# A change to a kernel

A Trainium2 kernel in raw Bass. Each change is traced through the code before it is run; then its result is given, and at the end why.

## The inputs

From the reference program:

~~~python
kernel_name = 'mk_prb_d2_jaxref_r4_862a79'
~~~

The reference program's inputs, by name, type and shape:

~~~text
L0_attn_x: float32 [2, 2048, 256]
L0_attn_Wqa: float32 [256, 64]
L0_attn_Wqb: float32 [64, 256]
L0_attn_Wkva: float32 [256, 32]
L0_attn_Wkvb: float32 [32, 128]
L0_attn_Wout: float32 [256, 256]
L0_attn_bout: float32 [256]
L0_ffn_Wg: float32 [256, 8]
L0_ffn_W_in: float32 [8, 256, 1024]
L0_ffn_W_out: float32 [8, 512, 256]
L1_attn_key_param: float32 [1, 32, 256]
L1_attn_Wq: float32 [256, 256]
L1_attn_bq: float32 [256]
L1_attn_Wk: float32 [256, 256]
L1_attn_bk: float32 [256]
L1_attn_Wv: float32 [256, 256]
L1_attn_bv: float32 [256]
L1_attn_Wo: float32 [256, 256]
L1_attn_bo: float32 [256]
L1_ffn_gate_w: float32 [8, 256]
L1_ffn_lb_bias: float32 [8]
L1_ffn_expert_gate_w: float32 [8, 128, 256]
L1_ffn_expert_up_w: float32 [8, 128, 256]
L1_ffn_expert_down_w: float32 [8, 256, 128]
L1_ffn_shared_gate_w: float32 [256, 256]
L1_ffn_shared_up_w: float32 [256, 256]
L1_ffn_shared_down_w: float32 [256, 256]
~~~

## The kernel

This version passes the check below. Parts that the changes do not touch are left out, as marked.

~~~python
from contextlib import ExitStack
import concourse.bass as bass
from concourse import mybir
F32 = mybir.dt.float32
BF16 = mybir.dt.bfloat16
U32 = mybir.dt.uint32
ALU = mybir.AluOpType
ACT = mybir.ActivationFunctionType
AX = mybir.AxisListType
P = 128
B, S, E = 2, 2048, 256
NT = B * S
TILES = NT // P
EC = E // P
CH = 512
NCH = NT // CH
TPC = CH // P
H, KVH, D = 16, 4, 16
QL, KVL = 64, 32
NX, TOPK, F = 8, 2, 512
# ... lines 21 to 25 left out
LAT = QL + KVL
COMB = LAT + NX
NEG = -1.0e30
PARTS = 3
VW = 32
RUNS = ((0, 3), (3, 2), (5, 1))
STACK = 6 * D
NQ = S // CH
QT = S // P
HEADS = B * H
class Steps:
    def __init__(self, eng, sem):
        self.eng, self.sem, self.n = eng, sem, 0
# ... lines 39 to 43 left out
def latents(nc, d, s):
    with ExitStack() as ctx:
        def sb(name, shape, dt=F32):
            return ctx.enter_context(nc.sbuf_tensor(name, shape, dt))
        def pb(name, shape, dt=F32):
            return ctx.enter_context(nc.psum_tensor(name, shape, dt))
        def sem(name):
            return ctx.enter_context(nc.semaphore("lat_" + name))
        ident = s["ident"]
# ... lines 53 to 82 left out
        pM = pb("pM", [P, 512])
# ... lines 84 to 118 left out
        def _(sp):
# ... lines 120 to 128 left out
            ):
                sp.dma_start(dst, src).then_inc(weights_in, 16)
            for u in range(2):
                sp.dma_start(x[u][:], x_rows[u]).then_inc(x_in[u], 16)
                sp.sem_inc(xn_out[u], 16)
                sp.sem_inc(v_out[u], 16)
                sp.sem_inc(parts_out[u], 16)
            def stores(j, more):
                for u in range(2):
# ... lines 138 to 145 left out
                    for k in range(PAIRS):
                        n, m = PAIRS * c + k, (PAIRS * u + k) % 2
                        sp.wait_ge(low_ready, 2 * n + 2)
                        rows = P if k < 2 else KVH * D
                        dst = d["q_parts"][:, k * P:(k + 1) * P] if k < 2 else d["k_parts"]
                        sp.dma_start(dst[:, :, bass.ds(c * CH, CH)].rearrange("a p n -> p a n"),
                                     parts[m][0:rows]).then_inc(parts_out[m], 16)
# ... lines 153 to 168 left out
        def _(act):
# ... lines 170 to 178 left out
            ):
                act.copy(dst, src).then_inc(swapped, 1)
            with act.Fori(0, ROUNDS) as j:
                for u in range(2):
# ... lines 183 to 186 left out
                    act.copy(xnT[u][:, 0], pT[:, 0]).then_inc(xnT_ready, 1)
                    act.copy(xnT[u][:, 1], pT[:, 1]).then_inc(xnT_ready, 1)
                    act.wait_ge(comb_made, c + 1)
                    act.copy(comb[u][:], pC[:]).then_inc(comb_ready, 1)
                    for k in range(PAIRS):
                        n, m = PAIRS * c + k, (PAIRS * u + k) % 2
                        rows = P if k < 2 else KVH * D
                        act.wait_ge(rot_ready, n + 1)
                        act.wait_ge(parts_out[m], 16 * (3 * j + (PAIRS * u + k) // 2 + 1))
                        act.copy(parts[m][0:rows, 0], rot[m][0:rows]).then_inc(high_ready, 1)
                        act.wait_ge(low_ready, 2 * n + 1)
                        act.copy(parts[m][0:rows, 1], rest[m][0:rows]).then_inc(high_ready, 1)
        @block.tensor
        def _(pe):
            pe.sem_inc(xnT_ready, 2)
            pe.sem_inc(comb_ready, 1)
            pe.sem_inc(vl_ready, 2)
            pe.sem_inc(pair_used, 4)
            pe.wait_ge(weights_in, 16 * 10)
            pe.wait_ge(swapped, 6)
            with pe.Fori(0, ROUNDS) as j:
                for u in range(2):
# ... lines 209 to 222 left out
                    for k in range(PAIRS):
                        n, m = PAIRS * c + k, (PAIRS * u + k) % 2
                        pe.wait_ge(pair_used, 2 * n + 2)
                        for a in range(2):
                            w = (wqb, wqb_swap)[a][:, k * P:(k + 1) * P] if k < 2 else (wk, wk_swap)[a][QL:LAT]
                            rows = slice(0, QL) if k < 2 else slice(QL, LAT)
                            dst = pR[m][0:P if k < 2 else KVH * D, a]
                            ins = pe.matmul(dst, w, comb[u][rows, :], start=True, stop=True)
                        ins.then_inc(pair_made, 1)
                        if k == 0:
                            for t in range(TPC):
                                cols = slice(t * P, (t + 1) * P)
# ... lines 235 to 238 left out
        def _(dve):
            for u in range(2):
                dve.memset(vtok[u][:], 0.0).then_inc(v_filled, 1)
                dve.wait_ge(v_filled, 2 * u + 1)
                dve.memset(vtok[u][:, :, :, D:D + 1], 1.0).then_inc(v_filled, 1)
            dve.wait_ge(v_filled, 4)
            dve.wait_ge(weights_in, 16 * 10)
            with dve.Fori(0, ROUNDS) as j:
                for u in range(2):
# ... lines 248 to 256 left out
                    dve.tensor_scalar(var_eps[:], mean_var[:, :, 1], LN_EPS, None, ALU.add).then_inc(var_ready, 1)
                    dve.wait_ge(std_ready, c + 1)
                    dve.reciprocal(rstd[:], std[:]).then_inc(rstd_ready, 1)
                    dve.wait_ge(rstd_ready, c + 1)
                    dve.wait_ge(xn_out[u], 16 * j + 16)
                    for t in range(TPC):
                        dve.tensor_scalar(xn[u][:, t], x[u][:, t], mean_var[:, t, 0:1], rstd[:, t:t + 1],
                                          ALU.subtract, ALU.mult).then_inc(xn_ready, 1)
                    for k in range(PAIRS):
                        n, m = PAIRS * c + k, (PAIRS * u + k) % 2
                        rows = P if k < 2 else KVH * D
                        at = bass.ds(c * CH, CH)
                        dve.wait_ge(pair_made, n + 1)
                        dve.tensor_tensor(by_cos[m][0:rows], pR[m][0:rows, 0], cos[0:rows, at],
                                          ALU.mult).then_inc(pair_used, 1)
                        dve.tensor_tensor(by_sin[m][0:rows], pR[m][0:rows, 1], sin[0:rows, at],
                                          ALU.mult).then_inc(pair_used, 1)
                        dve.wait_ge(pair_used, 2 * n + 6)
                        dve.tensor_tensor(rot[m][0:rows], by_cos[m][0:rows], by_sin[m][0:rows],
                                          ALU.add).then_inc(rot_ready, 1)
                        if k == 0:
# ... lines 278 to 281 left out
                            dve.tensor_copy(logits[:, bass.ds(c * TPC, TPC), :], pL).then_inc(vl_ready, 1)
                        dve.wait_ge(high_ready, 2 * n + 1)
                        dve.tensor_tensor(rest[m][0:rows], rot[m][0:rows], parts[m][0:rows, 0],
                                          ALU.subtract).then_inc(low_ready, 1)
                        dve.wait_ge(high_ready, 2 * n + 2)
                        dve.tensor_tensor(parts[m][0:rows, 2], rest[m][0:rows], parts[m][0:rows, 1],
                                          ALU.subtract).then_inc(low_ready, 1)
def routing(nc, d, s):
    with ExitStack() as ctx:
        def sb(name, shape, dt=F32):
            return ctx.enter_context(nc.sbuf_tensor("rt_" + name, shape, dt))
        def pb(name, shape, dt=F32):
            return ctx.enter_context(nc.psum_tensor("rt_" + name, shape, dt))
        def sem(name):
            return ctx.enter_context(nc.semaphore("rt_" + name))
# ... lines 297 to 313 left out
        before = sb("before", [P, TOPK * TILES, NX])
        ahead = sb("ahead", [P, TOPK * TILES, NX])
# ... lines 316 to 325 left out
        pB = pb("p_before", [P, TOPK * TILES * NX])
# ... lines 327 to 334 left out
        after = {}
# ... lines 336 to 345 left out
        def _(dve):
# ... lines 347 to 366 left out
            st.did(dve.tensor_reduce(total[:], exps[:], AX.X, ALU.add))
            st.all_done()
            st.did(dve.reciprocal(inv[:], total[:]))
            st.all_done()
            for k in range(TOPK):
                st.did(dve.tensor_tensor(prob[:, k], top_exp[:, k], inv[:], ALU.mult))
# ... lines 373 to 375 left out
            for e in range(NX):
                st.did(dve.tensor_tensor_scan(run_count[:, :, e], ones[:, 0:TOPK * TILES], tile_count[:, :, e],
                                              0.0, ALU.mult, ALU.add))
            st.all_done()
            st.did(dve.tensor_tensor(before[:], run_count[:], tile_count[:], ALU.subtract))
            st.all_done()
            st.did(dve.tensor_tensor(ahead[:], before[:], pB[:].rearrange("p (c e) -> p c e", e=NX), ALU.add))
            st.all_done()
            st.did(dve.tensor_tensor(before[:], ahead[:], chosen[:].rearrange("p k t e -> p (k t) e"), ALU.mult))
            st.all_done()
            st.did(dve.tensor_reduce(loc[:], before[:], AX.X, ALU.add))
# ... lines 387 to 389 left out
            st.did(dve.tensor_scalar(drop[:], loc[:], float(CAP), FAR, ALU.is_ge, ALU.mult))
            st.did(dve.scalar_tensor_tensor(slot[:], experts_flat, float(CAP), loc[:], ALU.mult, ALU.add))
            st.all_done()
            st.did(dve.tensor_scalar(slot_low[:], slot[:], float(SLOTS - 1), None, ALU.min))
            st.did(dve.tensor_tensor(slot_put[:], slot[:], drop[:], ALU.add))
            st.did(dve.tensor_tensor(kept[:], prob[:].rearrange("p k t -> p (k t)"), keep[:], ALU.mult))
# ... lines 396 to 398 left out
            st.did(dve.tensor_tensor(denom[:], kept[:, 0:TILES], kept[:, TILES:2 * TILES], ALU.add))
# ... lines 400 to 402 left out
            st.did(dve.reciprocal(inv_denom[:], denom_low[:]))
            st.all_done()
            for k in range(TOPK):
                st.did(dve.tensor_tensor(gates[:, k], kept[:, k * TILES:(k + 1) * TILES], inv_denom[:], ALU.mult))
        @block.scalar
        def _(act):
            act.wait_ge(dve_step, after["shifts"])
            act.activation(exps[:], shifted[:], ACT.Exp).then_inc(exp_ready, 1)
            act.activation(top_exp[:], top_shift[:], ACT.Exp).then_inc(exp_ready, 1)
        @block.tensor
        def _(pe):
            pe.wait_ge(consts_in, 32)
            pe.wait_ge(ones_ready, 1)
            pe.wait_ge(dve_step, after["chosen"])
            flat = chosen[:].rearrange("p k t e -> p (k t e)")
            pe.matmul(pB[:], below[:], flat, start=True, stop=True).then_inc(counted, 1)
            pe.matmul(pN[:], ones[:], flat, start=True, stop=True).then_inc(counted, 1)
def attention(nc, d, s):
    with ExitStack() as ctx:
        def sb(name, shape, dt=F32):
            return ctx.enter_context(nc.sbuf_tensor("at_" + name, shape, dt))
        def pb(name, shape, dt=F32):
            return ctx.enter_context(nc.psum_tensor("at_" + name, shape, dt))
# ... lines 426 to 432 stand in the diff
        qb = [sb(f"qb{u}", [STACK + MR, S], BF16) for u in range(2)]
        kb = [sb(f"kb{u}", [STACK + MR, S], BF16) for u in range(2)]
        vs = [sb(f"v{u}", [P, NQ, TPC, VW]) for u in range(2)]
        identb = sb("identb", [P, P], BF16)
        hide_f = sb("hide_f", [P, 2, P])
        hide = sb("hide", [P, 2, P], BF16)
        piece_max = sb("piece_max", [P, QT, NQ])
        neg_max = sb("neg_max", [P, QT])
        neg_rest = sb("neg_rest", [P, QT])
        max_parts = sb("max_parts", [P, 2, PARTS, QT // 2], BF16)
        max_rows = [sb(f"max_rows{i}", [PARTS * QT // 2, P], BF16) for i in range(2)]
        wt = [sb(f"wt{i}", [P, CH]) for i in range(NE_)]
        raw = [sb(f"raw{i}", [P, CH]) for i in range(2)]
        osum = sb("osum", [P, TPC, D + 1])
        oinv = sb("oinv", [P, TPC])
# ... lines 448 to 456 stand in the diff
        b_in = [sem(f"b_in{u}") for u in range(2)]
        max_in = [sem(f"max_in{i}") for i in range(2)]
# ... lines 459 to 466 stand in the diff
        o_ready = sem("o_ready")
        oT_made = sem("oT_made")
        o_step = sem("o_step")
        xrow_in = [sem(f"xrow_in{i}") for i in range(2)]
        put = [sem(f"put{i}") for i in range(2)]
        A = [(i, 512 * m, min(512, P * (i + 1) - 512 * m)) for i in range(QT) for m in range(i // 4 + 1)]
        Bp = [(j, kt, max(0, kt - 4 * j) * P) for j in range(NQ) for kt in range(4 * j + 4)]
        NPC = len(A)
        assert len(Bp) == NPC
# ... lines 476 to 481 stand in the diff
        def stack(dst, src, base, head, batch, q_side):
            for r, (g, n) in enumerate(RUNS):
                rows = dst[g * D:(g + n) * D, :]
                if q_side:
                    part = src[0:n, bass.ds(head * D, D), bass.ds(batch * S, S)].rearrange("a p n -> a p n")
# ... lines 487 to 494 stand in the diff
            for dst, src in ((hide_f[:, 0], d["c_hide_q"]), (hide_f[:, 1], d["c_hide_k"])):
                sp.dma_start(dst, src).then_inc(consts_in, 16)
            def load_a(n, u):
                wait(sp, a_made, NPC * (n - 1))
                for dst, src in (*stack(qa[u], d["q_parts"], 0, n % H, n // H, True),
                                 *stack(ka[u], d["k_parts"], 0, n % H // 4, n // H, False)):
                    sp.dma_start(dst, src).then_inc(a_in[u], 16)
            def load_b(n, u):
                wait(sp, wt_used, NPC * (n - 1))
                for dst, src in (*stack(qb[u], d["q_parts"], 0, n % H, n // H, True),
                                 *stack(kb[u], d["k_parts"], 0, n % H // 4, n // H, False)):
# ... lines 506 to 534 stand in the diff
                pool.memset(kb[u][STACK:STACK + MR], 1.0).then_inc(consts_ready, 1)
            for t in range(TILES):
                i = t % 2
                if t >= 2:
                    pool.wait_ge(put[i], 16 * TOPK * (t // 2))
                pool.dma_start(xrow[i][:], d["xn"][t * P:(t + 1) * P]).then_inc(xrow_in[i], 16)
                pool.wait_ge(xrow_in[i], 16 * (t // 2 + 1))
                for k in range(TOPK):
                    c = k * TILES + t
                    pool.indirect_dma_start(
                        out=d["buf"], out_offset=bass.IndirectOffsetOnAxis(ap=s["slot_put"][:, c:c + 1], axis=0),
                        in_=xrow[i][:], in_offset=None, bounds_check=SLOTS - 1, oob_is_err=False,
                    ).then_inc(put[i], 16)
            for i in range(2):
                pool.wait_ge(put[i], 16 * TOPK * (TILES // 2))
        @block.scalar
        def _(act):
# ... lines 552 to 607 stand in the diff
                if p == 0:
                    pe.wait_ge(b_in[u], 7 * 16 * (n // 2 + 1))
# ... lines 610 to 740 stand in the diff
            return ctx.enter_context(nc.sbuf_tensor("lw_" + name, shape, dt))
        def pb(name, shape, dt=F32):
            return ctx.enter_context(nc.psum_tensor("lw_" + name, shape, dt))
        def sem(name):
            return ctx.enter_context(nc.semaphore("lw_" + name))
        ident = s["ident"]
        gate_n = [sb(f"gate_n{i}", [P, E]) for i in range(2)]
        up_n = [sb(f"up_n{i}", [P, E]) for i in range(2)]
        down_n = [sb(f"down_n{i}", [P, EC, I1]) for i in range(2)]
        route_n = sb("route_n", [NX, E])
        pats = sb("pats", [NPAT, E])
# ... lines 752 to 759 left out
        diag_v = sb("diag_v", [P, 4, D])
# ... lines 761 to 768 left out
        pG = [pb(f"G{i}", [P, 2 * EC, I1]) for i in range(2)]
        pD = [pb(f"D{i}", [P, EC, P]) for i in range(2)]
        pS = pb("S", [P, EC, NPAT])
        pQ = pb("Q", [P, EC, E])
        pZ = pb("Z", [P, 512])
# ... lines 774 to 781 left out
        order = [("zeros", 1), ("diag_q", 1), ("bq_wide", 2), ("patsT", 1), ("wqT", 1), ("keysT", 2),
                 ("keysT4", 2), ("key_blocks", 2), ("values4", 1), ("values", 1), (("fold", 0), 1), (("fold", 1), 1),
# ... lines 784 to 792 left out
        def _(sp):
            for dst, src in (
# ... lines 795 to 797 left out
                (bv[:], d["bv"].rearrange("(o n) -> o n", o=1).to_broadcast([P, E])), (diag[:], d["c_diag"]),
                (diag_v[:], d["c_diag_v"]),
            ):
                sp.dma_start(dst, src, allow_slow_non_contiguous=True).then_inc(small_in, 16)
# ... lines 802 to 814 left out
        def _(pe):
# ... lines 816 to 848 left out
            for e in range(MLPS):
# ... lines 850 to 853 left out
                for k in range(EC):
                    cols = slice(k * P, (k + 1) * P)
# ... lines 856 to 862 left out
        def _(act):
            for e in range(MLPS):
                act.wait_ge(turned, 2 * e + 2)
                act.copy(s["gate_up"][:, e], pG[e % 2][:]).then_inc(kept, 1)
                act.copy(s["down"][:, e], pD[e % 2][:].rearrange("p k n -> p (k n)")).then_inc(kept, 1)
# ... lines 868 to 892 left out
            st.did(dve.tensor_tensor(s["values"][:], values4[:].rearrange("p (g n) -> p g n", g=4),
                                     diag_v[:].rearrange("p a n -> p (a n)").unsqueeze(1).to_broadcast([P, 4, 4 * D]),
                                     ALU.mult))
# ... lines 896 to 903 left out
def experts(nc, d, s):
    with ExitStack() as ctx:
        def sb(name, shape, dt=F32):
            return ctx.enter_context(nc.sbuf_tensor("ex_" + name, shape, dt))
        def pb(name, shape, dt=F32):
            return ctx.enter_context(nc.psum_tensor("ex_" + name, shape, dt))
        def sem(name):
            return ctx.enter_context(nc.semaphore("ex_" + name))
# ... lines 912 to 916 left out
        ident = s["ident"]
# ... lines 918 to 943 left out
        def wait(eng, sm, v):
            if not isinstance(v, int) or v > 0:
                eng.wait_ge(sm, v)
# ... lines 947 to 951 left out
        def _(sp):
# ... lines 953 to 956 left out
            def rows(m, i):
# ... lines 958 to 962 left out
            def round_(j, more):
                for i in range(PAIR):
                    m = PAIR * j + i
                    if i < PAIR - 2 or more:
                        rows(m + 2, i % 2)
                    store(m, i % 2)
                    if i == 0:
                        if not (isinstance(j, int) and j == 0):
                            weights(2 * j + 1, 1)
                    if i == PER and more:
                        weights(2 * j + 2, 0)
# ... lines 974 to 984 left out
        def _(pe):
            def turn(m, i):
                pe.wait_ge(x_loaded[i], 16 * (m // 2 + 1))
                wait(pe, xT_ready, m)
                for t in range(RT):
                    for k in range(EC):
                        ins = pe.transpose(pXT[:, k, t * P:(t + 1) * P], x[i][:, t, k * P:(k + 1) * P], ident[:])
                ins.then_inc(xT_made, 1)
            def hidden(m, i, w, f):
                wait(pe, h_ready, FC * m + f - 3)
                for a in range(2):
                    for k in range(EC):
                        cols = slice(a * F + f * P, a * F + (f + 1) * P)
# ... lines 998 to 1008 left out
            def round_(j, first, last):
                for i in range(PAIR):
                    m, w, b = PAIR * j + i, i // PER, i % 2
                    if i % PER == 0:
                        pe.wait_ge(w_loaded[w], 32 * j + 32)
                    pe.wait_ge(xT_ready, m + 1)
                    for f in range(FC):
                        hidden(m, b, w, f)
                        if f == 0 and not (last and i == PAIR - 1):
                            turn(m + 1, 1 - b)
                        if f == 1 and not (first and i == 0):
                            output(m - 1, 1 - b, (i - 1) % PAIR // PER)
# ... lines 1021 to 1027 left out
        def _(act):
# ... lines 1029 to 1031 left out
            def keep(m, i):
                act.wait_ge(y_made, m + 1)
                wait(act, y_stored[i], 16 * (m // 2))
                act.copy(y[i][:], pY[i][:]).then_inc(y_ready, 1)
            def round_(j, first):
                for i in range(PAIR):
                    m = PAIR * j + i
                    for f in range(FC):
                        gelus(m, f)
                        if f == 1 and not (first and i == 0):
                            keep(m - 1, 1 - i % 2)
# ... lines 1043 to 1047 left out
        def _(dve):
# ... lines 1049 to 1052 left out
            def round_(j, first, last):
                for i in range(PAIR):
                    m, b = PAIR * j + i, i % 2
                    for f in range(FC):
                        dve.wait_ge(act_ready, FC * m + f + 1)
                        if f == 0:
                            wait(dve, y_made, m - 1)
                        dve.tensor_tensor(hT[b][:, f, :], act_a[f][:], pH[f][:, 1, :], ALU.mult).then_inc(h_ready, 1)
                        if f == 0 and not (last and i == PAIR - 1):
                            xT_copy(m + 1, 1 - b)
# ... lines 1063 to 1067 left out
def mixing(nc, d, s):
    with ExitStack() as ctx:
        def sb(name, shape, dt=F32):
            return ctx.enter_context(nc.sbuf_tensor("mx_" + name, shape, dt))
        def pb(name, shape, dt=F32):
            return ctx.enter_context(nc.psum_tensor("mx_" + name, shape, dt))
        def sem(name):
            return ctx.enter_context(nc.semaphore("mx_" + name))
        ident = s["ident"]
# ... lines 1077 to 1096 left out
        pA = [pb(f"A{u}", [P, EC, P]) for u in range(2)]
# ... lines 1098 to 1120 left out
        def wait(eng, sm, v):
            if not isinstance(v, int) or v > 0:
                eng.wait_ge(sm, v)
# ... lines 1124 to 1133 left out
        def _(sp):
            sp.dma_start(w_out[:], d["Wout"].rearrange("(k p) n -> p k n", p=P)).then_inc(consts_in, 16)
            sp.dma_start(bout[:], d["bout"].rearrange("(o n) -> o n", o=1).to_broadcast([P, E])).then_inc(consts_in, 16)
            sp.dma_start(bo[:], d["bo"].rearrange("(o n) -> o n", o=1).to_broadcast([P, E])).then_inc(consts_in, 16)
            def tile(t, u):
# ... lines 1139 to 1141 left out
                sp.dma_start(at[u][:], s["attn"][:, bass.ds(t, 1), :].rearrange("p o n -> p (o n)")).then_inc(x_in[u], 16)
            rounds(sp, tile)
        @block.gpsimd
        def _(pool):
            def tile(t, u):
                wait(pool, sums, 4 * (t - 1))
                slots = s["slot_get"][:].rearrange("p (k t) -> p k t", k=TOPK)
                pool.tensor_copy(at_slot[u][:], slots[:, :, bass.ds(t, 1)].rearrange("p k o -> p (k o)")).then_inc(picked, 1)
                pool.wait_ge(picked, 2 * t + 1)
                pool.tensor_copy(gate[u][:], s["gates"][:, :, bass.ds(t, 1)].rearrange("p k o -> p (k o)")).then_inc(picked, 1)
# ... lines 1152 to 1191 left out
        def _(act):
            def turned(t, u):
                act.wait_ge(aT_made, t + 1)
                wait(act, w_made, t - 1)
                act.copy(aT[u][:], pA[u][:]).then_inc(aT_ready, 1)
            def rest(t, u):
# ... lines 1198 to 1202 left out
                act.copy(xnT[u][:], pT[u][:]).then_inc(xnT_ready, 1)
                act.wait_ge(xnT_ready, t + 1)
                dst = d["x1nT"][:, :, bass.ds(t * P, P)].rearrange("k p n -> p k n")
                act.dma_start(dst, xnT[u][:]).then_inc(xnT_out[u], 16)
# ... lines 1207 to 1223 left out
        def _(dve):
            dve.wait_ge(consts_in, 48)
            def total(t, u):
                dve.wait_ge(w_made, t + 1)
                dve.wait_ge(x_in[u], 32 * (t // 2 + 1))
                dve.tensor_tensor(part[u][:, 0], x[u][:], bout[:], ALU.add).then_inc(sums, 1)
                dve.wait_ge(sums, 4 * t + 1)
                dve.tensor_tensor(part[u][:, 1], pW[u][:], part[u][:, 0], ALU.add).then_inc(sums, 1)
# ... lines 1232 to 1255 left out
            def logits(t, u):
                dve.wait_ge(logits_made, t + 1)
                dst = s["logits"][:, bass.ds(t, 1), :].rearrange("p o n -> p (o n)")
# ... lines 1259 to 1271 left out
        def sem(name):
            return ctx.enter_context(nc.semaphore("wg_" + name))
# ... lines 1274 to 1299 left out
        after = {}
# ... lines 1301 to 1367 left out
def layer1(nc, d, s):
    with ExitStack() as ctx:
        def sb(name, shape, dt=F32):
            return ctx.enter_context(nc.sbuf_tensor("l1_" + name, shape, dt))
        def pb(name, shape, dt=F32):
            return ctx.enter_context(nc.psum_tensor("l1_" + name, shape, dt))
        def sem(name):
            return ctx.enter_context(nc.semaphore("l1_" + name))
        ident = s["ident"]
# ... lines 1377 to 1401 left out
        pO = pb("O", [P, E])
# ... lines 1403 to 1433 left out
        SORT_STEPS = SORTS + 3
# ... lines 1435 to 1437 left out
        def wait(eng, sm, v):
            if not isinstance(v, int) or v > 0:
                eng.wait_ge(sm, v)
# ... lines 1441 to 1452 left out
        def _(sp):
            sp.dma_start(seg[:], d["c_seg"]).then_inc(consts_in, 16)
            sp.dma_start(inv_k[:], d["c_inv_k"]).then_inc(consts_in, 16)
            for b in range(B):
                cols = slice(b * S, (b + 1) * S)
# ... lines 1458 to 1471 left out
        def _(pool):
# ... lines 1473 to 1479 left out
            def columns(c):
                wait(pool, z_made, TPC * c)
                cols = xT[:, :, bass.ds(c // NQ * S, S)].rearrange("p k (r j) -> p k j r", j=QT)
# ... lines 1483 to 1498 left out
        def _(pe):
# ... lines 1500 to 1535 left out
            def down(c, i):
# ... lines 1537 to 1540 left out
                for q in range(PD):
                    n = PD * (ADDS * c + i - 1) + q
                    wait(pe, sum_step, 2 * (n - PD + 1))
                    for t in range(2):
                        cols = slice((2 * q + t) * P, (2 * q + t + 1) * P)
# ... lines 1546 to 1566 left out
        def _(act):
            def mixed(c, t):
# ... lines 1569 to 1573 left out
                dst = s["mixed"][:, bass.ds(n, 1), :].rearrange("p o n -> p (o n)")
# ... lines 1575 to 1589 left out
        def _(dve):
# ... lines 1591 to 1596 left out
            def sort(c, u, k):
                size, dist = STAGES[k]
                first = SORT_STEPS * c + 2 * k
                src = z[u][:].rearrange("p t n -> p (t n)") if k == 0 else order[(k - 1) % 2][:]
                sv = src.rearrange("p (b n) -> p b n", n=size)
                dv = order[k % 2][:].rearrange("p (b n) -> p b n", n=size)
                half = size // 2
# ... lines 1604 to 1633 left out
            def add(c, u, i):
# ... lines 1635 to 1674 left out
def finish(nc, d, s):
    with ExitStack() as ctx:
        def sb(name, shape, dt=F32):
            return ctx.enter_context(nc.sbuf_tensor("fi_" + name, shape, dt))
        def pb(name, shape, dt=F32):
            return ctx.enter_context(nc.psum_tensor("fi_" + name, shape, dt))
        def sem(name):
            return ctx.enter_context(nc.semaphore("fi_" + name))
        ident = s["ident"]
# ... lines 1684 to 1689 left out
        pO = [pb(f"O{u}", [P, E]) for u in range(2)]
# ... lines 1691 to 1701 left out
        def wait(eng, sm, v):
            if not isinstance(v, int) or v > 0:
                eng.wait_ge(sm, v)
# ... lines 1705 to 1730 left out
        def _(pool):
            def tile(t, u):
                wait(pool, hT_made, t - 1)
                src = s["mixed"][:, bass.ds(t // H * QT, QT), bass.ds(t % H * D, D)]
# ... lines 1735 to 1811 left out
def constants():
# ... lines 1813 to 1818 left out
    hide = np.where(at[None, :] > at[:, None], f(NEG), f(0))
# ... lines 1820 to 1846 left out
~~~

## The check

Each version is built for the chip and then run in the instruction-level simulator with its race detector on. The run must end, and the outputs must be finite and agree with the reference within bounds. A version can fail by a data race, a semaphore race, a deadlock, NaN or inf, wrong values, a read of memory that it has not written, or a refusal by the build. The simulator fills memory that was never written with NaN and refuses most reads of bytes that still belong to an earlier tile. The race detector takes semaphore waits and drains, with what follows from them, as order. Queue order serves between TensorE's matmuls and transposes, except in the row-tile case below; on another engine it does not order a compute instruction's write after an earlier compute instruction's read, whatever the distance. It also counts as data races, when nothing orders them, two engines on one PSUM bank and 32-partition quadrant, reads included; two matmuls from different row tiles of one tiling mode into one bank and quadrant; and two Pool instructions in which different Q7 cores both read or both write the same 16 partitions, the cores being counted from each operand's start partition. A wait on an engine's compute instruction covers its earlier compute instructions. Most reads of SBUF or PSUM bytes last written under another tensor's name are refused, padding included.

## Change 1, to the kernel above

~~~diff
--- before.py
+++ after.py
@@ -426,7 +426,7 @@
         def sem(name):
             return ctx.enter_context(nc.semaphore("at_" + name))
         attn, ident = s["attn"], s["ident"]
-        NA, NB, NE_ = 2, 3, 4
+        NA, NB, NE_ = 3, 3, 5
         MR = PARTS
         qa = [sb(f"qa{u}", [STACK, S], BF16) for u in range(2)]
         ka = [sb(f"ka{u}", [STACK, S], BF16) for u in range(2)]
@@ -448,9 +448,11 @@
         xrow = [sb(f"xrow{i}", [P, E]) for i in range(2)]
         pA = [pb(f"A{i}", [P, CH]) for i in range(NA)]
         pB = [pb(f"B{i}", [P, CH]) for i in range(NB)]
-        pO = pb("O", [P, CH])
-        pX = pb("X", [P, TPC, P])
-        pM = pb("M", [P, P], BF16)
+        pO = [pb(f"O{i}", [P, CH]) for i in range(2)]
+        def pX_of(j):
+            return pO[j % 2][:].rearrange("p (t n) -> p t n", t=TPC)
+        def pM_of(b):
+            return pA[b][0:PARTS * QT // 2, 0:P // 2].bitcast(BF16)
         consts_in = sem("consts_in")
         consts_ready = sem("consts_ready")
         a_in = [sem(f"a_in{u}") for u in range(2)]
@@ -459,8 +461,6 @@
         a_made = sem("a_made")
         a_used = sem("a_used")
         max_step = sem("max_step")
-        maxT_made = sem("maxT_made")
-        maxT_ready = sem("maxT_ready")
         b_made = sem("b_made")
         wt_ready = sem("wt_ready")
         wt_used = sem("wt_used")
@@ -476,6 +476,11 @@
         HALF = [sum(1 for a in A if a[0] < QT // 2), NPC]
         END = [sum(1 for p in Bp if p[0] <= j) for j in range(NQ)]
         LAG = 2
+        M1_AT, M0_AT = 4, HALF[0] + 6
+        PER_A = NPC + 2
+        assert PER_A % NA == 0 and NPC % NE_ == 0
+        def a_step(p):
+            return p + (p > M1_AT) + (p > M0_AT)
         def wait(eng, sm, v):
             if not isinstance(v, int) or v > 0:
                 eng.wait_ge(sm, v)
@@ -487,8 +492,8 @@
                 else:
                     part = src[r:r + 1, bass.ds(head * D, D), bass.ds(batch * S, S)].to_broadcast([n, D, S])
                 yield rows, part
-        def pB_of(p):
-            return pB[p % NB]
+        def pB_of(p, u):
+            return pB[(p + u) % NB]
         block = ctx.enter_context(nc.Block())
         @block.sync
         def _(sp):
@@ -506,29 +511,29 @@
                     sp.dma_start(dst, src).then_inc(b_in[u], 16)
                 v = d["v"][bass.ds(n // H * NQ, NQ), bass.ds(n % H // 4, 1)].rearrange("c o p n -> p (c o) n")
                 sp.dma_start(vs[u][:].rearrange("p c t n -> p c (t n)"), v).then_inc(b_in[u], 16)
-            def max_store(n, u, half):
-                sp.wait_ge(maxT_ready, 2 * n + half + 1)
+            def max_store(n, u, half, copied):
+                sp.wait_ge(a_used, copied)
                 rows = qb[u][STACK:STACK + MR, half * S // 2:(half + 1) * S // 2]
                 sp.dma_start(rows.rearrange("a (t n) -> a t n", n=P),
                              max_rows[half][:]).then_inc(max_in[half], 16)
             def round_(n, u):
+                max_store(n, u, 1, PER_A * (n + 1) + M1_AT + 2)
                 load_b(n + 1, 1 - u)
                 load_a(n + 2, u)
-                for half in range(2):
-                    max_store(n + 1, 1 - u, half)
+                max_store(n + 1, 1 - u, 0, PER_A * (n + 1) + M0_AT + 3)
             load_a(0, 0)
             load_b(0, 0)
             load_a(1, 1)
-            max_store(0, 0, 0)
-            max_store(0, 0, 1)
+            max_store(0, 0, 0, M0_AT + 3)
             for n in range(2):
                 round_(n, n)
             with sp.Fori(1, HEADS // 2 - 1) as j:
                 for u in range(2):
                     round_(2 * j + u, u)
+            max_store(HEADS - 2, 0, 1, PER_A * (HEADS - 1) + M1_AT + 2)
             load_b(HEADS - 1, 1)
-            max_store(HEADS - 1, 1, 0)
-            max_store(HEADS - 1, 1, 1)
+            max_store(HEADS - 1, 1, 0, PER_A * (HEADS - 1) + M0_AT + 3)
+            max_store(HEADS - 1, 1, 1, PER_A * HEADS + 1)
         @block.gpsimd
         def _(pool):
             for u in range(2):
@@ -552,56 +557,53 @@
             act.wait_ge(consts_in, 32)
             act.copy(hide[:], hide_f[:]).then_inc(consts_ready, 1)
             act.copy(identb[:], ident[:]).then_inc(consts_ready, 1)
-            def max_copy(n, half):
-                act.wait_ge(maxT_made, 2 * n + half + 1)
-                wait(act, max_in[half], 16 * n)
-                act.copy(max_rows[half][:], pM[0:PARTS * QT // 2, :]).then_inc(maxT_ready, 1)
-            def round_(n, ahead):
-                for p in range(NPC):
-                    if ahead and p == HALF[0] + 5:
-                        max_copy(n + 1, 0)
-                    j, kt, q0 = Bp[p]
-                    N = NPC * n + p
-                    act.wait_ge(b_made, N + 1)
-                    wait(act, wt_used, N - NE_ + 1)
-                    act.activation(wt[p % NE_][:, q0:CH], pB_of(p)[:, q0:CH], ACT.Exp,
-                                   scale=D ** -0.5).then_inc(wt_ready, 1)
-                    for jj in range(NQ):
-                        if p == END[jj] + LAG - 1 and jj < NQ - 1:
-                            raw_copy(n, jj)
-                raw_copy(n, NQ - 1)
-                if ahead:
-                    max_copy(n + 1, 1)
             def raw_copy(n, j):
                 G = NQ * n + j
                 act.wait_ge(wt_used, NPC * n + END[j])
                 wait(act, oT_made, G - 1)
                 rows = P if j else VW
-                act.copy(raw[j % 2][0:rows], pO[0:rows]).then_inc(o_ready, 1)
-            max_copy(0, 0)
-            max_copy(0, 1)
+                act.copy(raw[j % 2][0:rows], pO[j % 2][0:rows]).then_inc(o_ready, 1)
+            def round_(n, u, first):
+                for p in range(NPC):
+                    j, kt, q0 = Bp[p]
+                    N = NPC * n + p
+                    act.wait_ge(b_made, N + 1)
+                    wait(act, wt_used, N - NE_ + 1)
+                    act.activation(wt[p % NE_][:, q0:CH], pB_of(p, u)[:, q0:CH], ACT.Exp,
+                                   scale=D ** -0.5).then_inc(wt_ready, 1)
+                    for jj in range(NQ):
+                        if p == (END[jj] + LAG) % NPC:
+                            if jj < NQ - 1:
+                                raw_copy(n, jj)
+                            elif not first:
+                                raw_copy(n - 1, jj)
             for n in range(2):
-                round_(n, True)
-            with act.Fori(1, HEADS // 2 - 1) as j:
+                round_(n, n, n == 0)
+            with act.Fori(1, HEADS // 2) as j:
                 for u in range(2):
-                    round_(2 * j + u, True)
-            round_(HEADS - 2, True)
-            round_(HEADS - 1, False)
+                    round_(2 * j + u, u, False)
+            raw_copy(HEADS - 1, NQ - 1)
         @block.tensor
         def _(pe):
             pe.wait_ge(consts_ready, 5)
             def piece_a(n, u, p):
                 i, k0, w = A[p]
-                N = NPC * n + p
+                N = PER_A * n + a_step(p)
+                b = a_step(p) % NA
                 if p == 0:
                     pe.wait_ge(a_in[u], 6 * 16 * (n // 2 + 1))
                 wait(pe, a_used, N - NA + 1)
                 diag = k0 + w == P * (i + 1)
-                ins = pe.matmul(pA[p % NA][:, 0:w], qa[u][:, i * P:(i + 1) * P], ka[u][:, k0:k0 + w],
+                ins = pe.matmul(pA[b][:, 0:w], qa[u][:, i * P:(i + 1) * P], ka[u][:, k0:k0 + w],
                                 start=True, stop=not diag)
                 if diag:
-                    ins = pe.matmul(pA[p % NA][:, w - P:w], identb[:], hide[:, 0], start=False, stop=True)
+                    ins = pe.matmul(pA[b][:, w - P:w], identb[:], hide[:, 0], start=False, stop=True)
                 ins.then_inc(a_made, 1)
+            def max_turn(n, half, N, b):
+                pe.wait_ge(max_step, 5 * (2 * n + half) + 5)
+                wait(pe, a_used, N - NA + 1)
+                pe.transpose(pM_of(b), max_parts[:, half].rearrange("p a t -> p (a t)"),
+                             identb[:]).then_inc(a_made, 1)
             def piece_b(n, u, p):
                 j, kt, q0 = Bp[p]
                 N = NPC * n + p
@@ -610,131 +612,161 @@
                     pe.wait_ge(max_in[0], 16 * (n + 1))
                 if p == END[1]:
                     pe.wait_ge(max_in[1], 16 * (n + 1))
-                wait(pe, wt_ready, N - NB + 1 if p >= NB else NPC * n)
+                wait(pe, wt_ready, N - NB + 1 + (u == 0 and p < 2))
                 diag = kt >= 4 * j
-                ins = pe.matmul(pB_of(p)[:, q0:CH], kb[u][:, kt * P:(kt + 1) * P],
+                ins = pe.matmul(pB_of(p, u)[:, q0:CH], kb[u][:, kt * P:(kt + 1) * P],
                                 qb[u][:, j * CH + q0:(j + 1) * CH], start=True, stop=not diag)
                 if diag:
-                    ins = pe.matmul(pB_of(p)[:, q0:q0 + P], identb[:], hide[:, 1], start=False, stop=True)
+                    ins = pe.matmul(pB_of(p, u)[:, q0:q0 + P], identb[:], hide[:, 1], start=False, stop=True)
                 ins.then_inc(b_made, 1)
             def values(n, u, p):
                 j, kt, q0 = Bp[p]
                 pe.wait_ge(wt_ready, NPC * n + p + 1)
                 if kt == 0:
-                    wait(pe, o_ready, NQ * n + j)
+                    wait(pe, o_step, 3 * (NQ * n + j - 2) + 1)
                 g = kt % 4 if j else 0
-                pe.matmul(pO[VW * g:VW * (g + 1), q0:CH], vs[u][:, kt // TPC, kt % TPC, :], wt[p % NE_][:, q0:CH],
-                          start=(kt < 4 if j else kt == 0), stop=(kt >= 4 * j if j else kt == 3)).then_inc(wt_used, 1)
+                pe.matmul(pO[j % 2][VW * g:VW * (g + 1), q0:CH], vs[u][:, kt // TPC, kt % TPC, :],
+                          wt[p % NE_][:, q0:CH], start=(kt < 4 if j else kt == 0),
+                          stop=(kt >= 4 * j if j else kt == 3)).then_inc(wt_used, 1)
             def turn(n, j):
                 G = NQ * n + j
                 pe.wait_ge(o_ready, G + 1)
-                wait(pe, o_step, 3 * (G - 1) + 1)
                 rows = P if j else VW
                 for t in range(TPC):
                     cols = raw[j % 2][0:rows, t * P:(t + 1) * P]
+                    dst = pX_of(j)[:, t, 0:rows]
                     if j:
-                        ins = pe.transpose(pX[:, t, :], cols, ident[:])
+                        ins = pe.transpose(dst, cols, ident[:])
                     else:
-                        ins = pe.matmul(pX[:, t, 0:rows], cols, ident[0:rows, 0:rows], start=True, stop=True)
+                        ins = pe.matmul(dst, cols, ident[0:rows, 0:rows], start=True, stop=True)
                 ins.then_inc(oT_made, 1)
-            def max_turn(n, half):
-                pe.wait_ge(max_step, 5 * (2 * n + half) + 5)
-                wait(pe, maxT_ready, 2 * n + half)
-                pe.transpose(pM[0:PARTS * QT // 2, :], max_parts[:, half].rearrange("p a t -> p (a t)"),
-                             identb[:]).then_inc(maxT_made, 1)
-            def round_(n, u, ahead):
+            def round_(n, u, first, ahead):
                 for p in range(NPC):
                     if ahead:
                         piece_a(n + 1, 1 - u, p)
-                        if p == HALF[0] + 3:
-                            max_turn(n + 1, 0)
+                    if p == M1_AT and ahead:
+                        max_turn(n, 1, PER_A * (n + 1) + M1_AT + 1, (M1_AT + 1) % NA)
+                    elif p == M1_AT:
+                        max_turn(n, 1, PER_A * (n + 1) + NA - 1, 0)
+                    if p == M0_AT and ahead:
+                        max_turn(n + 1, 0, PER_A * (n + 1) + M0_AT + 2, (M0_AT + 2) % NA)
                     piece_b(n, u, p)
                     if p >= LAG:
                         values(n, u, p - LAG)
-                    for j in range(NQ - 1):
-                        if p == END[j] + LAG + 1:
-                            turn(n, j)
-                for p in range(NPC - LAG, NPC):
-                    values(n, u, p)
-                turn(n, NQ - 1)
-                if ahead:
-                    max_turn(n + 1, 1)
+                    elif not first:
+                        values(n - 1, 1 - u, NPC - LAG + p)
+                    for j in range(NQ):
+                        if p == (END[j] + LAG + 2) % NPC:
+                            if j < NQ - 1:
+                                turn(n, j)
+                            elif not first:
+                                turn(n - 1, j)
             for p in range(NPC):
                 piece_a(0, 0, p)
-                if p == HALF[0] + 3:
-                    max_turn(0, 0)
-            max_turn(0, 1)
+                if p == M1_AT:
+                    pe.sem_inc(a_made, 1)
+                if p == M0_AT:
+                    max_turn(0, 0, M0_AT + 2, (M0_AT + 2) % NA)
             for n in range(2):
-                round_(n, n, True)
+                round_(n, n, n == 0, True)
             with pe.Fori(1, HEADS // 2 - 1) as j:
                 for u in range(2):
-                    round_(2 * j + u, u, True)
-            round_(HEADS - 2, 0, True)
-            round_(HEADS - 1, 1, False)
+                    round_(2 * j + u, u, False, True)
+            round_(HEADS - 2, 0, False, True)
+            round_(HEADS - 1, 1, False, False)
+            for p in range(NPC - LAG, NPC):
+                values(HEADS - 1, 1, p)
+            turn(HEADS - 1, NQ - 1)
         @block.vector
         def _(dve):
             dve.memset(piece_max[:], NEG).then_inc(consts_ready, 1)
             dve.wait_ge(consts_ready, 5)
             def maximum(n, p):
                 i, k0, w = A[p]
-                dve.wait_ge(a_made, NPC * n + p + 1)
-                dve.tensor_reduce(piece_max[:, i, k0 // CH:k0 // CH + 1], pA[p % NA][:, 0:w], AX.X,
+                dve.wait_ge(a_made, PER_A * n + a_step(p) + 1)
+                dve.tensor_reduce(piece_max[:, i, k0 // CH:k0 // CH + 1], pA[a_step(p) % NA][:, 0:w], AX.X,
                                   ALU.max).then_inc(a_used, 1)
-            def cut_max(n, half):
+            def max_copy(n, half, N, b):
+                dve.wait_ge(a_made, N + 1)
+                wait(dve, max_in[half], 16 * n)
+                dve.tensor_copy(max_rows[half][:], pM_of(b)).then_inc(a_used, 1)
+            def cut_max(n, half, step):
                 t = slice(half * QT // 2, (half + 1) * QT // 2)
                 base = 5 * (2 * n + half)
-                dve.wait_ge(a_used, NPC * n + HALF[half])
-                wait(dve, maxT_made, 2 * n + half - 1)
-                dve.tensor_reduce(neg_max[:, t], piece_max[:, t], AX.X, ALU.max, negate=True).then_inc(max_step, 1)
-                dve.wait_ge(max_step, base + 1)
-                dve.tensor_copy(max_parts[:, half, 0], neg_max[:, t]).then_inc(max_step, 1)
-                dve.wait_ge(max_step, base + 2)
-                dve.tensor_tensor(neg_rest[:, t], neg_max[:, t], max_parts[:, half, 0], ALU.subtract).then_inc(max_step, 1)
-                dve.wait_ge(max_step, base + 3)
-                dve.tensor_copy(max_parts[:, half, 1], neg_rest[:, t]).then_inc(max_step, 1)
-                dve.wait_ge(max_step, base + 4)
-                dve.tensor_tensor(max_parts[:, half, 2], neg_rest[:, t], max_parts[:, half, 1],
-                                  ALU.subtract).then_inc(max_step, 1)
-            def result(n, j):
+                if step:
+                    dve.wait_ge(max_step, base + step)
+                if step == 0:
+                    dve.wait_ge(a_used, PER_A * n + a_step(HALF[half] - 1) + 1)
+                    ins = dve.tensor_reduce(neg_max[:, t], piece_max[:, t], AX.X, ALU.max, negate=True)
+                elif step == 1:
+                    ins = dve.tensor_copy(max_parts[:, half, 0], neg_max[:, t])
+                elif step == 2:
+                    ins = dve.tensor_tensor(neg_rest[:, t], neg_max[:, t], max_parts[:, half, 0], ALU.subtract)
+                elif step == 3:
+                    ins = dve.tensor_copy(max_parts[:, half, 1], neg_rest[:, t])
+                else:
+                    ins = dve.tensor_tensor(max_parts[:, half, 2], neg_rest[:, t], max_parts[:, half, 1], ALU.subtract)
+                ins.then_inc(max_step, 1)
+            def result(n, j, step):
                 G = NQ * n + j
-                dve.wait_ge(oT_made, G + 1)
-                wait(dve, o_step, 3 * G)
-                if j:
-                    src = pX[:].rearrange("p t (g n) -> p t n g", g=4)[:, :, 0:D + 1, :]
-                    dve.tensor_reduce(osum[:], src, AX.X, ALU.add).then_inc(o_step, 1)
+                if step == 0:
+                    dve.wait_ge(oT_made, G + 1)
+                    wait(dve, o_step, 3 * G)
+                    if j:
+                        src = pX_of(j).rearrange("p t (g n) -> p t n g", g=4)[:, :, 0:D + 1, :]
+                        dve.tensor_reduce(osum[:], src, AX.X, ALU.add).then_inc(o_step, 1)
+                    else:
+                        dve.tensor_copy(osum[:], pX_of(j)[:, :, 0:D + 1]).then_inc(o_step, 1)
+                elif step == 1:
+                    dve.wait_ge(o_step, 3 * G + 1)
+                    dve.reciprocal(oinv[:], osum[:, :, D]).then_inc(o_step, 1)
                 else:
-                    dve.tensor_copy(osum[:], pX[:, :, 0:D + 1]).then_inc(o_step, 1)
-                dve.wait_ge(o_step, 3 * G + 1)
-                dve.reciprocal(oinv[:], osum[:, :, D]).then_inc(o_step, 1)
-                dve.wait_ge(o_step, 3 * G + 2)
-                tile0 = n // H * QT + j * TPC
-                dst = attn[:, bass.ds(tile0, TPC), bass.ds(n % H * D, D)]
-                dve.tensor_tensor(dst, osum[:, :, 0:D], oinv[:].unsqueeze(2).to_broadcast([P, TPC, D]),
-                                  ALU.mult).then_inc(o_step, 1)
-            def round_(n, ahead):
+                    dve.wait_ge(o_step, 3 * G + 2)
+                    tile0 = n // H * QT + j * TPC
+                    dst = attn[:, bass.ds(tile0, TPC), bass.ds(n % H * D, D)]
+                    dve.tensor_tensor(dst, osum[:, :, 0:D], oinv[:].unsqueeze(2).to_broadcast([P, TPC, D]),
+                                      ALU.mult).then_inc(o_step, 1)
+            CUT_1 = {0: (0,), 1: (1, 2), 2: (3, 4)}
+            CUT_0 = {HALF[0] + k: (k,) for k in range(5)}
+            def round_(n, first, ahead):
                 for p in range(NPC):
                     if ahead:
                         maximum(n + 1, p)
-                        if p == HALF[0] - 1:
-                            cut_max(n + 1, 0)
-                    for j in range(NQ - 1):
-                        if p == END[j] + LAG + 2:
-                            result(n, j)
-                if ahead:
-                    cut_max(n + 1, 1)
-                result(n, NQ - 1)
+                    for step in CUT_1.get(p, ()):
+                        cut_max(n, 1, step)
+                    if p == M1_AT and ahead:
+                        max_copy(n, 1, PER_A * (n + 1) + M1_AT + 1, (M1_AT + 1) % NA)
+                    elif p == M1_AT:
+                        max_copy(n, 1, PER_A * (n + 1), 0)
+                    if ahead:
+                        for step in CUT_0.get(p, ()):
+                            cut_max(n + 1, 0, step)
+                        if p == M0_AT:
+                            max_copy(n + 1, 0, PER_A * (n + 1) + M0_AT + 2, (M0_AT + 2) % NA)
+                    for j in range(NQ):
+                        step = (p - END[j] - LAG - 3) % NPC
+                        if step < 3:
+                            if j < NQ - 1:
+                                result(n, j, step)
+                            elif not first:
+                                result(n - 1, j, step)
             for p in range(NPC):
                 maximum(0, p)
-                if p == HALF[0] - 1:
-                    cut_max(0, 0)
-            cut_max(0, 1)
+                if p == M1_AT:
+                    dve.sem_inc(a_used, 1)
+                for step in CUT_0.get(p, ()):
+                    cut_max(0, 0, step)
+                if p == M0_AT:
+                    max_copy(0, 0, M0_AT + 2, (M0_AT + 2) % NA)
             for n in range(2):
-                round_(n, True)
+                round_(n, n == 0, True)
             with dve.Fori(1, HEADS // 2 - 1) as j:
                 for u in range(2):
-                    round_(2 * j + u, True)
-            round_(HEADS - 2, True)
-            round_(HEADS - 1, False)
+                    round_(2 * j + u, False, True)
+            round_(HEADS - 2, False, True)
+            round_(HEADS - 1, False, False)
+            for step in range(3):
+                result(HEADS - 1, NQ - 1, step)
 def layer1_weights(nc, d, s):
     with ExitStack() as ctx:
         def sb(name, shape, dt=F32):
~~~

### Trace

1. The hunks, in order.
 - Constants: `NA` goes 2 to 3, `NE_` 4 to 5 (one more 2 KiB `wt` slot).
 - PSUM: `pX` and `pM` go; `pO` becomes two banks; `pX_of` views `pO[j % 2]`; `pM_of` is a bf16 view of `pA[b]`.
 - Semaphores: `maxT_made` and `maxT_ready` go; `a_made` and `a_used` now carry 42 steps per head (`PER_A`).
 - `pB_of` gains `u`.
 - SP: `max_store` waits on `a_used`; the half-1 store moves to the next round.
 - ACT: `max_copy` leaves; `raw_copy` of j=3 slips into the next round.
 - PE: `max_turn` joins the `pA` stream; `values` and `turn` tails slip a round; the prologue gains `pe.sem_inc(a_made, 1)`.
 - DVE: `max_copy` arrives, `cut_max` and `result` are split into steps; the prologue gains `dve.sem_inc(a_used, 1)`.

2. Constants. `A` has 4·(1+2+3+4) = 40 pieces, so `NPC` = 40 and `HALF[0]` = 12. `END` = [4, 12, 24, 40], `M1_AT` = 4, `M0_AT` = 18. 42 % 3 = 0 and 40 % 5 = 0, so both asserts hold. PSUM is 3 + 3 + 2 = 8 banks, the whole of it and no more. Two KiB more SBUF is small growth.

3. `pM_of`: rows 0:24, 64 fp32 columns viewed as 128 bf16. The transpose of `[128, 24]` bf16 gives `[24, 128]` bf16. The Trainium skill's PSUM page lets a transpose write the input dtype uncast, and an even, aligned unit-step run lands in place. DVE reads it as bf16 into SBUF, which is legal, under the same tensor name that was written.

4. The A stream. `a_step`: p=4 gives 4, p=5 gives 6, p=18 gives 19, p=19 gives 21. The gaps 5 and 20 are the two transposes, both in bank 2. PE waits `a_used` ≥ N − 2, so step N−3, the last user of the bank, has been read. The DVE order is maximum 4, copy (step 5), maximum 5, and likewise 18, copy (20), 19. Each reader waits its own index + 1 on `a_made`. The last round has no stream: `max_turn` gets N = 1346 and waits 1344, all earlier uses; the copy waits 1345; the final store waits 42·32 + 1 = 1345. The counts meet.

5. Does the untouched `wait(sp, a_made, NPC * (n - 1))` fall short, now that a head counts 42? For `load_a(2, 0)` it asks 40, while pieces 38 and 39 of head 0 are steps 40 and 41. Before it on the same SP stream, `max_store(n, u, 1, PER_A * (n + 1) + M1_AT + 2)` waits `a_used` ≥ 48 for n=0, which needs every maximum of head 0, hence every matmul on `qa[0]`. In general the store waits 42(n+1)+6 before `load_a(n + 2, u)`. The stale number is harmless because of that line.

6. `qb` and `vs`. `load_b(n+1)` waits `wt_used` ≥ 40n, which includes the slipped `values(n - 1, 1 - u, 38/39)` at p=0, 1 of round n. `max_store(n, 1)` writes rows 96:99 of `qb[u]`, last read by head n−2; round n−1 already waited for 40(n−1). Its result is needed at p=12 (`END[1]`), and DVE copies it at p=4.

7. `cut_max`. The half-1 reduction of head n runs at p=0 of round n, while `maximum(n+1, 12)` is the first overwrite of `piece_max[:, 8]`. Same-engine order does not protect that write, but step 1 waits `max_step` ≥ base + 1, after the read. The half-0 reduction waits `a_step(11) + 1` = 13 and is ready at p=12. `max_step` runs 10n..10n+5 for half 0 and 10n+5..10n+10 for half 1, matching issue order. The dropped `maxT_made` wait guarded `max_parts`; `max_copy` now waits `a_made` past the transpose before the next cut of that half. `max_rows` keeps its `max_in` wait of 16n.

8. `pB`. Even rounds end with p=38 in bank 2 and p=39 in bank 0; odd p=0 takes bank 1, last used by N−3. Odd rounds end with 38 in bank 0 and 39 in bank 1; even p=0 takes bank 0, last used by N−2, needing `wt_ready` ≥ N−1. `N - NB + 1 + (u == 0 and p < 2)` gives N−1, and the same for p=1. p=2 takes bank 2, last used five back. At n=0 the values −1, 0, 0 are skipped. `wt[p % 5]` is guarded by `N - NE_ + 1` = N−4.

9. `pO`. ACT copies j after `wt_used` reaches `END[j]`, at p=6, 14, 26 and 2. `turn` runs at 8, 16, 28 and 4 after `o_ready` G+1, writing the bank just copied. `result` step 0 reads it at DVE p=9, 17, 29 and 5. The bank's next `values` start at p=14, 26, 2 and 6, with `3 * (NQ * n + j - 2) + 1`: for j=2 that is result (n,0) step 0, for j=0 it is (n−1,2), for j=1 it is (n−1,3). Each is later than its reader. Neighbouring j use different banks, so the ACT read and the PE writes do not share one. For j=0 only quadrant 0 is copied, and the matmuls with `ident[0:32, 0:32]` fill all 128 partitions of the 17 columns read. Each later group clears its own quadrant with `start`. `raw`, `osum` and `oinv` keep waits G−1, 3G and 3G+1.

10. Deadlock. PE p=6 needs DVE p=5, which needs `turn` at PE p=4, which needs ACT after exp p=2, which needs PE p=2. `max_turn` at PE p=4 needs cuts at DVE p=0..2; the one at 18 needs cuts at 12..16. `piece_b` p=0 needs the half-0 store from the previous round's p=18. ACT's last round ends with `raw_copy(31, 3)`, fed by PE's trailing `values`. No cycle appears.

11. The prologue `sem_inc`. PE issues it right behind `piece_a(0, 0, 4)`. DVE's `maximum(0, 4)` waits `a_made` ≥ 5. Could 4 matmul increments plus the bare one make 5 before matmul 4 lands? The Trainium skill's PSUM page says an increment on a trailing nop is no completion signal, so on silicon this is open. `dve.sem_inc(a_used, 1)` has the same shape. The check states that a wait on an engine's compute instruction covers its earlier compute instructions. If `sem_inc` counts as such an instruction, the fifth increment is matmul 4 and the sixth is the bare one, from one stream in program order. The printed lines do not settle how `sem_inc` is modelled. After the prologue, every filler step is a real transpose or copy that increments on completion.

12. Weighing. Bank rotation, shifted tails and counts close. The riskiest new access is `load_a` over `qa[u]`, closed by the `max_store` wait on `a_used` ahead of it. The open risk is the bare increment in the prologue, which could show as a semaphore race on `a_made` if the check follows the chip. The check's in-order rule favours it being accepted, so a pass is the forecast, with moderate confidence.

Verdict before the run: it passes the check (chance of passing: 64 in 100).

### Result

The version failed with a semaphore race.

~~~text
SemaphoreRace: PE (I-2238) increments semaphore 142:at_a_made from 5 to 6 and is not ordered after DVE (I-4531)'s wait for it >= 3, which can be met by PE (I-2232) (incremented it to 3) and also by this update: on hardware the wait may pass after either.
~~~

## Trying a fix

Step 11 names it: I-2238 is the bare `pe.sem_inc(a_made, 1)`, 5 to 6; the wait for 3 is `maximum(0, 2)`'s, and I-2232 is piece 2's last matmul. Waiting for the engine's own five increments supplies the missing order; `dve.sem_inc(a_used, 1)` needs the same.

~~~diff
--- before.py
+++ after.py
@@ -665,4 +665,5 @@
                 piece_a(0, 0, p)
                 if p == M1_AT:
+                    pe.wait_ge(a_made, M1_AT + 1)
                     pe.sem_inc(a_made, 1)
                 if p == M0_AT:
@@ -754,4 +755,5 @@
                 maximum(0, p)
                 if p == M1_AT:
+                    dve.wait_ge(a_used, M1_AT + 1)
                     dve.sem_inc(a_used, 1)
                 for step in CUT_0.get(p, ()):
~~~

Each filler now follows increments 1 to 5 of its own semaphore, hence every increment that an earlier wait counted. Both waits are fed by work already issued on the same engine, so they add no cycle, and all counts and sizes stay. The remaining risks are the order between a filler and the next increment, and a second fault that the stop in the prologue hid. A pass is likely. Chance of passing: 85 in 100.

The patched version passed the check.

The message and the pass show that the PE's filler was short of order after the earlier increments of `a_made`; that the DVE's filler lacked the same on `a_used` is read from the code. The waits cure that. Asking for all five is not excess: DVE waits for 3, 4 and 5, and PE for 4 and 5, could each have been met early. The `a_used` hunk was not tested alone, and the patched version was not run on a chip.

## Why change 1 failed

An increment that a wait did not count is safe if it is ordered after that wait or after the increments counted. The Trainium skill's PSUM page supplies the rest: the sequencer waits only for earlier instructions to be dispatched. Before the change every `a_made` and `a_used` increment rode on a matmul or a maximum. A chip would be exposed too: DVE could read `pA[2]` early, while the PE writes that bank.

The trace in hindsight. Step 11 found the right line but let it go. "If `sem_inc` counts as such an instruction, the fifth increment is matmul 4 and the sixth is the bare one" assumed that a sequencer op follows the matmuls' completion. The page cited in the same step denies that, and the check's statement that a wait on an engine's compute instruction covers its earlier compute instructions does not turn a bare increment into a completion signal.

The step also tested only the wait for 5. At p=4 PE has waited for `a_used` ≥ 2, so only matmuls 0 and 1 are known complete, and the waits for 3, 4 and 5 are all exposed. Step 12 then used the same rule to favour a pass.

The "same shape" remark on `dve.sem_inc(a_used, 1)` was right but not followed to PE's wait for 4 at step 6 of the A stream: maxima 0 to 2 plus the bare increment meet it before maximum 3 has finished reading bank 0. So step 4's "so step N−3, the last user of the bank, has been read" is false in the prologue for N = 6 and N = 7, where the waits for 4 and 5 could count the bare increment in place of a maximum.

To carry over. When a bare `sem_inc` fills a gap in a semaphore that engine instructions also increment on completion, look at every wait on that semaphore that does not count it. The bare increment is safe if it is ordered after that wait, or after the increments that the wait counts.
